# Splitting the final FFN's down-projection, residual and output store of the last batch by token tile

A Trainium2 kernel in raw Bass, reviewed for correctness before it was run.

## The reference

~~~python
import numpy as np
import jax
import jax.numpy as jnp
def _softmax(x, axis=-1):
    return jax.nn.softmax(x, axis=axis)
def _gelu(x):
    return jax.nn.gelu(x, approximate=True)
def _silu(x):
    return jax.nn.silu(x)
def _sigmoid(x):
    return jax.nn.sigmoid(x)
def _layernorm(x, axis=-1, eps=1e-05):
    m = jnp.mean(x, axis=axis, keepdims=True)
    v = jnp.var(x, axis=axis, keepdims=True)
    return (x - m) / jnp.sqrt(v + eps)
def _scatter_add(tgt, idx, src, axis=0):
    return tgt.at[idx].add(src)
def _segment_sum(src, seg, n):
    return jax.ops.segment_sum(src, seg, n)
kernel_name = 'mk_macaron_d1_jaxref_r8_60d043'
def setup_inputs(seed: int=0):
    np.random.seed(seed)
    _w = jnp.asarray
    def _L0_attn_setup():
        import jax, jax.numpy as jnp
        import numpy as np
        B, N, DIM = (2, 256, 256)
        HEADS, DIM_HEAD, GQA = (16, 64, 4)
        KV_HEADS = HEADS // GQA
        DIM_INNER = HEADS * DIM_HEAD
        KV_INNER = KV_HEADS * DIM_HEAD
        THETA = 10000.0
        def _rotate_half(t):
            t1, t2 = jnp.split(t, 2, axis=-1)
            return jnp.concatenate([-t2, t1], axis=-1)
        key = jax.random.key(seed)
        k1, k2, k3 = jax.random.split(key, 3)
        x = jax.random.normal(k1, (B, N, DIM), dtype=jnp.float32)
        gamma = jnp.ones((DIM,), dtype=jnp.float32)
        w_qkv = jax.random.normal(k2, (DIM, DIM_INNER + 2 * KV_INNER), dtype=jnp.float32) * DIM ** (-0.5)
        w_out = jax.random.normal(k3, (DIM_INNER, DIM), dtype=jnp.float32) * DIM_INNER ** (-0.5)
        return {'x': x, 'gamma': gamma, 'w_qkv': w_qkv, 'w_out': w_out}
    _L0_attn_in = _L0_attn_setup()
    def _L0_ffn_setup():
        import jax, jax.numpy as jnp
        import numpy as np
        DIM_IN = 256
        DIM_HIDDEN = 1024
        key = jax.random.key(seed)
        k_x, k_g, k_u, k_d = jax.random.split(key, 4)
        s_in = 1.0 / np.sqrt(DIM_IN)
        s_hid = 1.0 / np.sqrt(DIM_HIDDEN)
        x = jax.random.normal(k_x, (4, 256, DIM_IN), dtype=jnp.float32)
        w_gate = jax.random.uniform(k_g, (DIM_HIDDEN, DIM_IN), jnp.float32, -s_in, s_in)
        w_up = jax.random.uniform(k_u, (DIM_HIDDEN, DIM_IN), jnp.float32, -s_in, s_in)
        w_down = jax.random.uniform(k_d, (DIM_IN, DIM_HIDDEN), jnp.float32, -s_hid, s_hid)
        return {'x': x, 'w_gate': w_gate, 'w_up': w_up, 'w_down': w_down}
    _L0_ffn_in = _L0_ffn_setup()
    _d = {'L0_attn_x': _L0_attn_in['x'], 'L0_attn_gamma': _L0_attn_in['gamma'], 'L0_attn_w_qkv': _L0_attn_in['w_qkv'], 'L0_attn_w_out': _L0_attn_in['w_out'], 'L0_ffn_w_gate': _L0_ffn_in['w_gate'], 'L0_ffn_w_up': _L0_ffn_in['w_up'], 'L0_ffn_w_down': _L0_ffn_in['w_down']}
    _x0 = _d['L0_attn_x']
    _d['L0_attn_x'] = jax.random.normal(jax.random.fold_in(jax.random.key(seed), 1), (8, 256, 256), dtype=_x0.dtype)
    del _x0
    return _d
def reference(L0_attn_x, L0_attn_gamma, L0_attn_w_qkv, L0_attn_w_out, L0_ffn_w_gate, L0_ffn_w_up, L0_ffn_w_down):
    def _L0_attn_ref(x, gamma, w_qkv, w_out):
        import jax, jax.numpy as jnp
        import numpy as np
        B, N, DIM = (2, 256, 256)
        HEADS, DIM_HEAD, GQA = (16, 64, 4)
        KV_HEADS = HEADS // GQA
        DIM_INNER = HEADS * DIM_HEAD
        KV_INNER = KV_HEADS * DIM_HEAD
        THETA = 10000.0
        def _rotate_half(t):
            t1, t2 = jnp.split(t, 2, axis=-1)
            return jnp.concatenate([-t2, t1], axis=-1)
        b, n, _ = x.shape
        norm = jnp.linalg.norm(x, axis=-1, keepdims=True)
        x_n = x / jnp.maximum(norm, 1e-12) * DIM ** 0.5 * gamma
        qkv = (x_n @ w_qkv).reshape(b, n, HEADS + 2 * KV_HEADS, DIM_HEAD)
        q = qkv[..., :HEADS, :]
        k = qkv[..., HEADS:HEADS + KV_HEADS, :]
        v = qkv[..., HEADS + KV_HEADS:, :]
        pos = jnp.arange(n, dtype=jnp.float32)
        inv_freq = THETA ** (-(jnp.arange(0, DIM_HEAD, 2, dtype=jnp.float32) / DIM_HEAD))
        freqs = pos[:, None] * inv_freq[None, :]
        rot = jnp.concatenate([freqs, freqs], axis=-1)[:, None, :]
        cos, sin = (jnp.cos(rot), jnp.sin(rot))
        q = q * cos + _rotate_half(q) * sin
        k = k * cos + _rotate_half(k) * sin
        k = jnp.tile(k, (1, 1, GQA, 1))
        v = jnp.tile(v, (1, 1, GQA, 1))
        q = q * DIM_HEAD ** (-0.5)
        sim = jnp.einsum('bihd,bjhd->bhij', q, k)
        causal_mask = jnp.triu(jnp.ones((n, n), dtype=bool), 1)
        sim = jnp.where(causal_mask, -jnp.finfo(sim.dtype).max, sim)
        attn = jax.nn.softmax(sim, axis=-1)
        out = jnp.einsum('bhij,bjhd->bihd', attn, v)
        out = out.reshape(b, n, DIM_INNER)
        return out @ w_out
    def _L0_ffn_ref(x, w_gate, w_up, w_down):
        import jax, jax.numpy as jnp
        import numpy as np
        DIM_IN = 256
        DIM_HIDDEN = 1024
        gate = jnp.einsum('bsd,hd->bsh', x, w_gate)
        up = jnp.einsum('bsd,hd->bsh', x, w_up)
        gated = jax.nn.silu(gate) * up
        return jnp.einsum('bsh,dh->bsd', gated, w_down)
    x = L0_attn_x
    x = x + 0.5 * _L0_ffn_ref(_layernorm(x, axis=-1), L0_ffn_w_gate, L0_ffn_w_up, L0_ffn_w_down)
    x = x + _L0_attn_ref(_layernorm(x, axis=-1), L0_attn_gamma, L0_attn_w_qkv, L0_attn_w_out)
    x = x + 0.5 * _L0_ffn_ref(_layernorm(x, axis=-1), L0_ffn_w_gate, L0_ffn_w_up, L0_ffn_w_down)
    return x
_drawn_inputs = setup_inputs
def setup_inputs(seed=0):
    import zlib
    import numpy as np
    out = dict(_drawn_inputs(seed))
    spreads = {'L0_attn_gamma': (1.0, 0.2)}
    factors = {}
    for name, (base, spread) in spreads.items():
        noise = np.random.default_rng([zlib.crc32(name.encode()), seed]).standard_normal(out[name].shape)
        drawn = base * np.exp(spread * noise) if base else spread * noise
        out[name] = jnp.asarray(drawn.astype(out[name].dtype))
    for name, factor in factors.items():
        out[name] = (out[name] * factor).astype(out[name].dtype)
    return out
~~~

## The kernel before

This version passed the check below.

Parts that the change does not touch are left out, as marked.

~~~python
import numpy as np
import concourse.bass as bass
from concourse import mybir
from contextlib import ExitStack
F32 = mybir.dt.float32
F32R = mybir.dt.float32r
ALU = mybir.AluOpType
ACT = mybir.ActivationFunctionType
BATCH, SEQ, DIM = 8, 256, 256
HEADS, KV_HEADS, DH = 16, 4, 64
GROUP = HEADS // KV_HEADS
HID = 1024
P = 128
NT = SEQ // P
KC = DIM // P
QKV = (HEADS + 2 * KV_HEADS) * DH
PAIRS = HID // (2 * P)
OC = HEADS * DH // P
MASKED = -3.0e38
EPS = 1e-5
NORM_MIN = 1e-12
GROUPS = NT * KV_HEADS
def key_blocks(n):
    return n // KV_HEADS + 1
TRANSPOSES = dict(opening=22, turn=21, ending=20)
TILE0_DONE = dict(opening=(5, 6, 7), turn=(2, 4, 3), ending=(1, 2, 3))
class Turn:
    def __init__(self, per_turn):
        self.per_turn, self.now = per_turn, None
    def at(self, semaphore, count):
        if self.now is None:
            return max(count, 0)
        per_turn = self.per_turn[semaphore.name]
        assert count > 0 and per_turn
        return (self.now - 1) * per_turn + count
    def apart(self, engine, semaphore, count):
        value = self.at(semaphore, count)
        return value if self.now is None else engine.to_reg(value)
def tally(**kinds):
    return {kind: 0 for kind in kinds}
# ... lines 41 to 44 left out
JOBS = dict(T=TRANSPOSES["turn"], Q=6, S=GROUPS, V=GROUPS, OT=GROUPS // 2, Y=NT, F=2 * PAIRS, D=2, LN=3, X=1)
def build(nc, x, w_gate, w_up, w_down, w_qkv, w_out, gamma, rope, mask, eye, out):
    ctx = ExitStack()
    with ctx:
        def sb(name, shape, dt=F32):
            return ctx.enter_context(nc.sbuf_tensor(name, shape, dt))
        raised = {}
        def sig(name, per_turn=0):
            semaphore = ctx.enter_context(nc.semaphore(name))
# ... lines 54 to 56 left out
        up_w = [sb(f"up_{s}", [P, KC, HID], F32R) for s in ("hi", "lo")]
        down_w = [sb(f"down_{s}", [P, HID // P, DIM], F32R) for s in ("hi", "lo")]
        qkv_w = [sb(f"qkv_{s}", [P, KC, QKV], F32R) for s in ("hi", "lo")]
        out_w = [sb(f"out_{s}", [P, OC, DIM], F32R) for s in ("hi", "lo")]
        gamma_sb = sb("gamma_sb", [P, KC])
        rope_sb = sb("rope_sb", [P, NT, 2, DH])
        mask_sb = sb("mask_sb", [P, SEQ])
        eye_sb = sb("eye_sb", [P, P])
        exponent = sb("exponent", [P, 2, NT])
        x_in = sb("x_in", [P, NT, DIM])
        x1_next = sb("x1_next", [P, NT, DIM])
        x1 = sb("x1", [P, NT, DIM])
        x2 = sb("x2", [P, NT, DIM])
        y_out = sb("y_out", [P, NT, DIM])
        xn = sb("xn", [P, NT, DIM])
        xf_t = [sb(f"xf_t_{s}", [P, KC, SEQ], F32R) for s in ("hi", "lo")]
        xa_t = [sb(f"xa_t_{s}", [P, KC, SEQ], F32R) for s in ("hi", "lo")]
# ... lines 74 to 82 left out
        k_rot = sb("k_rot", [P, KV_HEADS, 2, DH])
        q_t = sb("q_t", [P, NT, HEADS, P], F32R)
        k_t = sb("k_t", [P, KV_HEADS, 2, SEQ], F32R)
        v_halves = sb("v_halves", [P, NT, KV_HEADS, 2 * DH], F32R)
        probs = sb("probs", [P, 4, GROUP, SEQ])
        neg_max = sb("neg_max", [P, 4, GROUP])
        row_sum = sb("row_sum", [P, 4, GROUP])
        inv_sum = sb("inv_sum", [P, 4, GROUP])
        with nc.sbuf_tensor("rope_c", [P, 2, 8, DH], F32) as rope_c:
            with nc.sbuf_tensor("rope_s", [P, 2, 8, DH], F32) as rope_s:
                pass
        p_odd = [sb(f"p_odd_{s}", [P, NT, GROUP * P], F32R) for s in ("hi", "lo")]
        p_even = [sb(f"p_even_{s}", [P, NT, GROUP * P], F32R) for s in ("hi", "lo")]
        p_t = [p_even, p_odd]
        o_sums = sb("o_sums", [P, GROUP * P])
        o_t = [sb(f"o_t_{s}", [P, NT, 2, GROUP, P], F32R) for s in ("hi", "lo")]
        bank = [ctx.enter_context(nc.psum_tensor(f"bank{i}", [P, 512], F32)) for i in range(8)]
        Q_BANKS, S_BANKS, Y_BANKS, T_BANKS = (0, 1, 4), (0, 1), (0, 1), (2, 3)
        O_BANK, G_BANK, U_BANK, D_BANK = 4, 5, 6, 7
        def t_bank(c):
            return bank[T_BANKS[(c["T"] - c["T0"]) % 2]]
        eye_in, gamma_in, rope_in = sig("eye_in"), sig("gamma_in"), sig("rope_in")
        w_in = [sig(f"w_in{i}") for i in range(4)]
        w_hi, w_lo, w_lo_pool = sig("w_hi"), sig("w_lo"), sig("w_lo_pool")
        exponents_set, zeros_set = sig("exponents_set"), sig("zeros_set")
        x0_loaded, x_loaded = sig("x0_loaded"), sig("x_loaded", 16)
        x_sent = sig("x_sent", 16)
        x1_kept = sig("x1_kept", 1)
        ln_var = sig("ln_var", JOBS["LN"])
        ln_pow = sig("ln_pow", JOBS["LN"])
        xn_ready = sig("xn_ready", JOBS["LN"])
        t_ready, t_hi, t_lo = (sig(n, JOBS["T"]) for n in ("t_ready", "t_hi", "t_lo"))
        q_ready = sig("q_ready", 6)
        rope_mul, rope_sum = sig("rope_mul", 6), sig("rope_sum", 6)
        v_done = sig("v_done", NT)
        s_ready, s_used = sig("s_ready", 2 * GROUPS), sig("s_used", 2 * GROUPS)
        low_copied, low_masked = (sig(n, 2 * KV_HEADS) for n in ("low_copied", "low_masked"))
        e_done, r_done, p_done = (sig(n, GROUPS) for n in ("e_done", "r_done", "p_done"))
        o_ready, o_small, o_sum = (sig(n, JOBS["V"]) for n in ("o_ready", "o_small", "o_sum"))
        o_hi, o_lo = (sig(n, JOBS["OT"]) for n in ("o_hi", "o_lo"))
        y_ready, y_used = sig("y_ready", NT), sig("y_used", NT)
        g_ready, u_ready, th_done, gate_used, mul_done, h_hi, h_lo, dn_done = (
            sig(n, JOBS["F"]) for n in
            ("g_ready", "u_ready", "th_done", "gate_used", "mul_done", "h_hi", "h_lo", "dn_done"))
        d_used = sig("d_used", JOBS["D"])
        DVE_OWN = 3 * 2 + 4 + NT
        dve_own = sig("dve_own", DVE_OWN)
        def piece(w, dst, part, k=None):
            return w[part], [d[part] for d in dst], k
        every, width = slice(None), QKV // 2
        halves = [slice(0, HID // 2), slice(HID // 2, HID)]
        chunk_halves = [slice(0, HID // P // 2), slice(HID // P // 2, HID // P)]
        pieces = [piece(w, dst, (every, every, h)) for h in halves for w, dst in ((w_gate, gate_w), (w_up, up_w))]
        pieces += [piece(w_down, down_w, (every, h, every)) for h in chunk_halves]
        pieces += [piece(w_qkv, qkv_w, (every, slice(k, k + 1), slice(i, i + width)), k)
                   for k in range(KC) for i in (0, width)]
        pieces += [piece(w_out, out_w, (every, h, every)) for h in chunk_halves]
        W_GATE_UP, W_QKV, W_ALL = 4, 6 + 2 * KC, len(pieces)
        ON_POOL = [i for i in range(W_GATE_UP, W_ALL) if pieces[i][2] is None]
        def lo_done(i):
            before = sum(j <= i for j in ON_POOL)
            return (w_lo_pool, before) if i in ON_POOL else (w_lo, i + 1 - before)
        def stage(i):
            _, a, n = pieces[i][0].shape
# ... lines 147 to 149 left out
        def _(sp):
            turn = Turn(raised)
            def rows(array, m):
                return array[bass.ds(m, 1)].rearrange("o (t p) d -> p (o t) d", p=P)
            sp.dma_start(x2[:], rows(x, 0)).then_inc(x0_loaded, 16)
            for i, (src, _, _) in enumerate(pieces):
                if i >= 4:
                    sp.wait_ge(*lo_done(i - 4))
                sp.dma_start(stage(i), src).then_inc(w_in[i % 4], 16)
                if i == 0:
                    sp.dma_start(eye_sb[:], eye).then_inc(eye_in, 16)
                    sp.dma_start(gamma_sb[:], gamma).then_inc(gamma_in, 16)
                if i == W_GATE_UP - 1:
                    sp.dma_start(x_in[:], rows(x, 1)).then_inc(x_loaded, 16)
                if i == W_QKV - 1:
                    sp.dma_start(rope_sb[:], rope).then_inc(rope_in, 16)
                    sp.dma_start(mask_sb[:], mask).then_inc(x_sent, 16)
            sp.wait_ge(d_used, turn.at(d_used, 2))
            sp.dma_start(x_in[:], rows(x, 2)).then_inc(x_loaded, 16)
            with sp.Fori(1, BATCH - 2) as turn.now:
                sp.wait_ge(d_used, turn.at(d_used, 3))
                sp.dma_start(x_in[:], rows(x, turn.now + 2)).then_inc(x_loaded, 16)
                sp.wait_ge(d_used, turn.at(d_used, 4))
                sp.dma_start(rows(out, turn.now - 1), y_out[:]).then_inc(x_sent, 16)
            turn.now = None
            used = 2 + 2 * (BATCH - 3)
            for m, more in ((BATCH - 3, 2), (BATCH - 2, 3), (BATCH - 1, 4)):
                sp.wait_ge(d_used, turn.at(d_used, used + more))
                sp.dma_start(rows(out, m), y_out[:]).then_inc(x_sent, 16)
            sp.wait_ge(x_sent, turn.at(x_sent, 16 + 16 * BATCH))
        @block.gpsimd
        def _(pool):
            turn, per_turn = Turn(raised), dict(T=JOBS["T"], Q=JOBS["Q"], S=JOBS["S"], F=JOBS["F"], LN=JOBS["LN"],
                                                OT=JOBS["OT"], LM=2 * KV_HEADS)
            c = tally(**per_turn, T0=0)
            nc.gpsimd.memset(exponent[:, 0], -0.5).then_inc(exponents_set, 1)
            nc.gpsimd.memset(exponent[:, 1], 0.5).then_inc(exponents_set, 1)
            pool.wait_ge(exponents_set, turn.at(exponents_set, 2))
            def split_lo(i):
                pool.wait_ge(w_hi, turn.at(w_hi, i + 1))
                _, dst, _ = pieces[i]
                nc.gpsimd.tensor_tensor(dst[1], stage(i), dst[0].bitcast(F32), ALU.subtract).then_inc(w_lo_pool, 1)
            def powers():
                pool.wait_ge(ln_var, turn.at(ln_var, c["LN"] + 1))
                nc.gpsimd.tensor_tensor(power_out[:], power_in[:], exponent[:], ALU.pow
                                        ).then_inc(ln_pow, 1)
                c["LN"] += 1
            def rope_add(part, t, i):
                slot = c["Q"] % 2
                pool.wait_ge(rope_mul, turn.at(rope_mul, c["Q"] + 1))
                pool.wait_ge(t_ready, turn.at(t_ready, c["T0"] + (TILE0_DONE[part][i] if t else 0)))
                if i < 2:
                    nc.gpsimd.tensor_tensor(
                        q_rot[:, i], rope_c[:, slot].rearrange("p h d -> p (h d)"),
                        rope_s[:, slot].rearrange("p h d -> p (h d)"), ALU.add).then_inc(rope_sum, 1)
                else:
                    for copy in range(2):
                        last = nc.gpsimd.tensor_tensor(
                            k_rot[:, :, copy, :], rope_c[:, slot, 0:KV_HEADS],
                            rope_s[:, slot, 0:KV_HEADS], ALU.add)
                    last.then_inc(rope_sum, 1)
                c["Q"] += 1
            def low_mask():
                n, pair = c["LM"] // 2 % KV_HEADS, c["LM"] % 2
                pool.wait_ge(low_copied, turn.at(low_copied, c["LM"] + 1))
                part = probs[:, n, 2 * pair:2 * pair + 2, 0:P]
                nc.gpsimd.tensor_tensor(part, part, mask_sb[:, SEQ - P:].unsqueeze(1).broadcast_to([P, 2, P]), ALU.add
                                        ).then_inc(low_masked, 1)
                c["LM"] += 1
            def normalise():
# ... lines 220 to 222 left out
                nc.gpsimd.tensor_tensor(
                    part, part, inv_sum[:, slot].unsqueeze(2).broadcast_to([P, GROUP, keys]),
                    ALU.mult).then_inc(p_done, 1)
                c["S"] += 1
            def hidden_lo():
                slot = c["F"] % 2
                pool.wait_ge(h_hi, turn.at(h_hi, c["F"] + 1))
                pool.wait_ge(dn_done, turn.at(dn_done, c["F"] - 1))
                nc.gpsimd.tensor_tensor(
                    hid_lo[:, slot].rearrange("p c n -> p (c n)"), hid[:, slot],
# ... lines 233 to 246 left out
            rope_add("opening", 0, 2), hidden_lo(), rope_add("opening", 1, 0), rope_add("opening", 1, 1)
            pool.wait_ge(x_sent, turn.at(x_sent, 16))
            low_mask(), low_mask(), rope_add("opening", 1, 2), low_mask(), low_mask(), normalise(), low_mask()
            low_mask(), low_mask(), low_mask(), normalise(), hidden_lo(), normalise(), normalise(), normalise()
# ... lines 251 to 273 left out
        def _(act):
            turn, per_turn = Turn(raised), dict(T=JOBS["T"], S=JOBS["S"], V=JOBS["V"], OT=JOBS["OT"], F=JOBS["F"],
                                                H=JOBS["F"], Y=JOBS["Y"], D=JOBS["D"], LC=2 * KV_HEADS)
# ... lines 277 to 308 left out
            def keep_x1():
                act.wait_ge(y_used, turn.at(y_used, c["Y"]))
                act.wait_ge(d_used, turn.at(d_used, c["D"]))
                nc.scalar.activation(x1[:], x1_next[:], ACT.Copy).then_inc(x1_kept, 1)
# ... lines 313 to 329 left out
            def small_half(n):
# ... lines 331 to 334 left out
                rows, other = slice(DH * odd, DH * odd + DH), slice(DH - DH * odd, 2 * DH - DH * odd)
                nc.scalar.activation(o_sums[rows], bank[O_BANK][other], ACT.Copy).then_inc(o_small, 1)
                c["V"] += 1
            def outputs_hi():
# ... lines 339 to 350 left out
            def hidden_hi():
                slot = c["H"] % 2
                act.wait_ge(mul_done, turn.at(mul_done, c["H"] + 1))
                act.wait_ge(dn_done, turn.at(dn_done, c["H"] - 1))
                nc.scalar.activation(hid_hi[:, slot].rearrange("p c n -> p (c n)"), hid[:, slot], ACT.Copy
                                     ).then_inc(h_hi, 1)
# ... lines 357 to 395 left out
        def _(dve):
            turn, per_turn = Turn(raised), dict(T=JOBS["T"], Q=JOBS["Q"], S=JOBS["S"], R=JOBS["S"], V=JOBS["V"],
                                         Y=JOBS["Y"], F=JOBS["F"], D=JOBS["D"], LN=JOBS["LN"], X=1, A=1, W=1,
# ... lines 399 to 404 left out
            def split_lo(i):
# ... lines 406 to 408 left out
                nc.vector.scalar_tensor_tensor(out=dst[1], in0=stage(i), scalar=scale, in1=dst[0].bitcast(F32),
                                               op0=ALU.mult, op1=ALU.subtract).then_inc(w_lo, 1)
            def statistics(src):
                for t in range(NT):
                    last = nc.vector.bn_stats(stats[:, t], src[:, t])
# ... lines 414 to 422 left out
                nc.vector.tensor_scalar(power_in[:, 0], mean_var[:, :, 1], EPS, None, ALU.add)
                nc.vector.tensor_copy(power_in[:, 1], mean_var[:, :, 1]).then_inc(ln_var, 1)
            def first_statistics():
                dve.wait_ge(x_loaded, turn.at(x_loaded, 16 * (c["X"] + 1)))
                statistics(x_in)
                c["X"] += 1
            def attention_statistics():
                dve.wait_ge(d_used, turn.at(d_used, c["D"]))
                statistics(x1_next)
            def second_statistics(src):
                dve.wait_ge(y_used, turn.at(y_used, c["Y"]))
                statistics(src)
            def normal_rows(src, unit=False):
                dve.wait_ge(ln_pow, turn.at(ln_pow, c["LN"] + 1))
                dve.wait_ge(t_ready, turn.at(t_ready, c["T"]))
# ... lines 438 to 452 left out
                c["LN"] += 1
            def lo(dst, src, hi):
                dve.wait_ge(t_hi, turn.at(t_hi, c["T"] + 1))
                nc.vector.tensor_tensor(dst, src, hi.bitcast(F32), ALU.subtract).then_inc(t_lo, 1)
                c["T"] += 1
            def x_lo(dst):
# ... lines 459 to 475 left out
            def rope_products(t, i):
# ... lines 477 to 483 left out
                for s in range(2):
                    to, of = slice(half * s, half * s + half), slice(half - half * s, DH - half * s)
                    last = nc.vector.tensor_tensor(rope_s[:, slot, 0:heads, to], src[:, :, of],
                                                   rope_sb[:, t, 1, to].unsqueeze(1).broadcast_to([P, heads, half]),
                                                   ALU.mult)
                last.then_inc(rope_mul, 1)
                c["Q"] += 1
                if i == 2:
                    vals = b[:, KV_HEADS * DH:2 * KV_HEADS * DH].rearrange("p (a e d) -> p a e d", a=2, e=2)
                    pair = v_halves[:, t].rearrange("p (a e) (s d) -> p a (e s) d", a=2, s=2)
                    settle(nc.vector.tensor_copy(pair[:, :, 0:4:3], vals))
                    nc.vector.tensor_tensor(pair[:, :, 1:3], vals, pair[:, :, 0:4:3].bitcast(F32), ALU.subtract
                                            ).then_inc(v_done, 1)
            def mask_max(pair):
                slot, keys = c["S"] % 4, P * key_blocks(c["S"] % GROUPS)
                n = c["S"] % GROUPS
                second_tile = n >= KV_HEADS
                semaphore = s_ready if second_tile else low_masked
                count = 2 * c["S"] if second_tile else c["S"] // GROUPS * 2 * KV_HEADS + 2 * n
                value = turn.apart(dve, semaphore, count + pair + 1)
                if turn.now is not None:
                    dve.wait_ge(eye_in, 16)
                dve.wait_ge(semaphore, value)
                for g in range(2 * pair, 2 * pair + 2):
                    part = probs[:, slot, g, 0:keys]
                    last = nc.vector.tensor_tensor_reduce(
                        part, bank[S_BANKS[pair]][:, g % 2 * SEQ:g % 2 * SEQ + keys],
                        mask_sb[:, SEQ - keys:SEQ] if second_tile else part, -DH ** -0.5, 3.4e38, ALU.add, ALU.min,
                        neg_max[:, slot, g:g + 1])
                last.then_inc(s_used, 1)
                c["S"] += pair
            def inverse():
                slot = c["R"] % 4
                dve.wait_ge(e_done, turn.at(e_done, c["R"] + 1))
                nc.vector.reciprocal(inv_sum[:, slot], row_sum[:, slot]).then_inc(r_done, 1)
                c["R"] += 1
            def add_large_half(n):
                rows = slice(DH * (n % 2), DH * (n % 2) + DH)
                dve.wait_ge(o_small, turn.at(o_small, c["V"] + 1))
                nc.vector.tensor_tensor(o_sums[rows], o_sums[rows], bank[O_BANK][rows], ALU.add).then_inc(o_sum, 1)
                c["V"] += 1
            def attention_residual(dst, t):
                dve.wait_ge(y_ready, turn.at(y_ready, c["Y"] + 1))
                dve.wait_ge(x1_kept, turn.at(x1_kept, c["Y"] // NT + 1))
                dve.wait_ge(d_used, turn.at(d_used, c["D"]))
                nc.vector.tensor_tensor(dst[:, t], bank[Y_BANKS[t]][:, 0:DIM], x1[:, t], ALU.add
                                        ).then_inc(y_used, 1)
                c["Y"] += 1
            def gate_product():
                slot = c["F"] % 2
                dve.wait_ge(th_done, turn.at(th_done, c["F"] + 1))
                nc.vector.scalar_tensor_tensor(out=hid[:, slot], in0=hid[:, slot], scalar=1.0, in1=bank[G_BANK][:],
                                               op0=ALU.add, op1=ALU.mult).then_inc(gate_used, 1)
            def up_product():
                slot = c["F"] % 2
                dve.wait_ge(u_ready, turn.at(u_ready, c["F"] + 1))
                dve.wait_ge(gate_used, turn.at(gate_used, c["F"] + 1))
                nc.vector.tensor_tensor(hid[:, slot], hid[:, slot], bank[U_BANK][:], ALU.mult
                                        ).then_inc(mul_done, 1)
                c["F"] += 1
            def ffn_residual(dst, src):
                dve.wait_ge(dn_done, turn.at(dn_done, PAIRS * (c["D"] + 1)))
                if dst is x1_next:
                    dve.wait_ge(x1_kept, turn.at(x1_kept, c["A"]))
                    c["A"] += 1
                else:
                    dve.wait_ge(x_sent, turn.at(x_sent, 16 + 16 * c["W"]))
                    c["W"] += 1
                nc.vector.scalar_tensor_tensor(
                    out=dst[:].rearrange("p t d -> p (t d)"), in0=bank[D_BANK][:], scalar=0.25,
                    in1=src[:].rearrange("p t d -> p (t d)"), op0=ALU.mult, op1=ALU.add
                ).then_inc(d_used, 1)
                c["D"] += 1
            nc.vector.memset(o_sums[:], 0.0).then_inc(zeros_set, 1)
            c["T0"] = -1
            dve.wait_ge(x0_loaded, turn.at(x0_loaded, 16))
            statistics(x2), normal_rows(x2), split_lo(0), x_lo(xf_t), split_lo(1), first_statistics()
            gate_product(), up_product(), split_lo(2), gate_product(), split_lo(3), up_product(), split_lo(6)
            gate_product(), up_product(), split_lo(7), gate_product(), up_product(), normal_rows(x_in), split_lo(8)
            x_lo(xf_t), split_lo(9), ffn_residual(x1_next, x2), attention_statistics(), gate_product(), up_product()
            normal_rows(x1_next, True), x_lo(xa_t), gate_product(), up_product()
            dve.wait_ge(rope_in, turn.at(rope_in, 16))
            rope_products(0, 0), rope_products(0, 1), rope_products(0, 2), rope_products(1, 0), q_lo(0, 0)
            rope_products(1, 1), q_lo(0, 1), k_lo(0), gate_product(), rope_products(1, 2), mask_max(0), mask_max(1)
            q_lo(1, 1), up_product(), mask_max(0), inverse(), mask_max(1), q_lo(1, 0), mask_max(0), mask_max(1)
            k_lo(1), p_lo(0, 0), inverse(), mask_max(0), mask_max(1), inverse(), mask_max(0), mask_max(1)
            add_large_half(0), p_lo(1, 0), mask_max(0), inverse(), mask_max(1), inverse(), add_large_half(1)
            p_lo(2, 0), mask_max(0), mask_max(1), gate_product(), inverse(), mask_max(0), p_lo(3, 0), up_product()
            inverse(), add_large_half(2), p_lo(4, 1), p_lo(4, 0), add_large_half(3), mask_max(1), p_lo(5, 1)
            p_lo(5, 0), inverse(), add_large_half(4), p_lo(6, 1), p_lo(6, 0), ffn_residual(x1_next, x_in)
            add_large_half(5), p_lo(7, 0), attention_statistics(), p_lo(7, 1), add_large_half(6)
            normal_rows(x1_next, True), attention_residual(x2, 0), add_large_half(7), x_lo(xa_t)
            attention_residual(x2, 1)
            before = dict(c)
            with dve.Fori(1, BATCH - 1) as turn.now:
                c["T0"] = c["T"]
                first_statistics(), rope_products(0, 0), rope_products(0, 1), normal_rows(x_in), rope_products(0, 2)
                x_lo(xf_t), rope_products(1, 0), q_lo(0, 0), gate_product(), second_statistics(x2), up_product()
                k_lo(0), q_lo(0, 1), gate_product(), rope_products(1, 1), up_product(), mask_max(0)
                rope_products(1, 2), mask_max(1), gate_product(), up_product(), mask_max(0), normal_rows(x2)
                q_lo(1, 0), mask_max(1), mask_max(0), q_lo(1, 1), inverse(), gate_product(), mask_max(1), inverse()
                x_lo(xf_t), up_product(), mask_max(0), k_lo(1), mask_max(1), inverse(), gate_product(), p_lo(0, 0)
                mask_max(0), inverse(), mask_max(1), p_lo(1, 0), add_large_half(0), mask_max(0), up_product()
                inverse(), mask_max(1), add_large_half(1), p_lo(2, 0), mask_max(0), p_lo(3, 0), gate_product()
                mask_max(1), up_product(), inverse(), add_large_half(2), mask_max(0), p_lo(4, 1), p_lo(4, 0)
                inverse(), ffn_residual(x1_next, x_in), add_large_half(3), mask_max(1), gate_product(), p_lo(5, 1)
                p_lo(5, 0), up_product(), add_large_half(4), inverse(), p_lo(6, 1), gate_product(), p_lo(6, 0)
                add_large_half(5), up_product(), attention_statistics(), p_lo(7, 1), p_lo(7, 0), add_large_half(6)
                normal_rows(x1_next, True), add_large_half(7), x_lo(xa_t), ffn_residual(y_out, x2)
                attention_residual(x2, 0), attention_residual(x2, 1)
            turn.now = None
            after_loop(c, before, per_turn, BATCH - 2)
            c["T0"] = c["T"]
            second_statistics(x2), rope_products(0, 0), rope_products(0, 1), normal_rows(x2), rope_products(0, 2)
            q_lo(0, 0), q_lo(0, 1), rope_products(1, 0), k_lo(0), rope_products(1, 1), x_lo(xf_t), mask_max(0)
            mask_max(1), rope_products(1, 2), mask_max(0), mask_max(1), q_lo(1, 0), inverse(), q_lo(1, 1)
            mask_max(0), inverse(), k_lo(1), mask_max(1), gate_product(), p_lo(0, 0), up_product(), mask_max(0)
            inverse(), mask_max(1), p_lo(1, 0), add_large_half(0), mask_max(0), mask_max(1), inverse(), mask_max(0)
            gate_product(), add_large_half(1), mask_max(1), inverse(), mask_max(0), p_lo(2, 0), mask_max(1)
            p_lo(3, 0), inverse(), mask_max(0), add_large_half(2), mask_max(1), inverse(), p_lo(4, 0)
            add_large_half(3), p_lo(4, 1), up_product(), p_lo(5, 1), inverse(), p_lo(5, 0), add_large_half(4)
            gate_product(), p_lo(6, 1), add_large_half(5), p_lo(6, 0), up_product(), p_lo(7, 1), p_lo(7, 0)
            add_large_half(6), add_large_half(7), attention_residual(x_in, 0), gate_product()
            attention_residual(x_in, 1), second_statistics(x_in), up_product(), normal_rows(x_in), x_lo(xf_t)
            gate_product(), up_product(), ffn_residual(y_out, x2), gate_product(), up_product(), gate_product()
            up_product(), gate_product(), up_product(), ffn_residual(y_out, x_in)
        @block.tensor
        def _(pe):
            turn, per_turn = Turn(raised), dict(T=JOBS["T"], Q=JOBS["Q"], S=JOBS["S"], O=JOBS["V"], Y=JOBS["Y"],
                                        F=JOBS["F"], DN=JOBS["F"], D=JOBS["D"], LN=JOBS["LN"], V=NT,
                                        last0=JOBS["T"], last1=JOBS["T"])
            c = tally(**per_turn, T0=0, P0=0, Q0=0, O0=0, qk0=0, qk1=0, ff=0, xa=0, p0=0, p1=0)
            def product(dst, a, b, start, stop, shared=False):
                for i, (x, y) in enumerate(((0, 0), (0, 1), (1, 0))):
                    last = nc.tensor.matmul(dst, a[x], b[y], start=start and i == 0, stop=stop and i == 2,
                                            skip_group_check=shared)
                return last
            def transposes(blocks):
                last_use = f"last{(c['T'] - c['T0']) % 2}"
                pe.wait_ge(t_lo, turn.at(t_lo, c[last_use]))
                for i, block_in in enumerate(blocks):
                    last = nc.tensor.transpose(t_bank(c)[:, i * P:i * P + P], block_in, eye_sb[:])
                last.then_inc(t_ready, 1)
                c["T"] += 1
# ... lines 628 to 633 left out
            def q_transposes(part, t, i):
                pe.wait_ge(rope_sum, turn.at(rope_sum, c["Q0"] + 3 * t + i + 1))
                if i < 2:
                    transposes([q_rot[:, i, a * P:a * P + P] for a in range(4)])
                else:
                    transposes([k_rot[:, j].rearrange("p c d -> p (c d)") for j in range(KV_HEADS)])
                assert t or TILE0_DONE[part][i] == c["T"] - c["T0"]
                c[f"qk{t}"] = c["T"]
            def qkv(t, i):
                if t == 0 and i == 0:
                    pe.wait_ge(t_lo, turn.at(t_lo, c["xa"]))
                if t == 0 and i < 2:
                    pe.wait_ge(y_used, turn.at(y_used, c["Y"] - 1 + i))
                elif t == 1 and i < 2:
                    pe.wait_ge(rope_mul, turn.at(rope_mul, c["Q"] - 2))
                elif t == 1:
                    pe.wait_ge(v_done, turn.at(v_done, c["V"]))
                rows = slice(t * P, t * P + P)
                for k in range(KC):
                    last = product(bank[Q_BANKS[i]][:], [x[:, k, rows] for x in xa_t],
                                   [w[:, k, 512 * i:512 * i + 512] for w in qkv_w], k == 0, k == KC - 1)
                last.then_inc(q_ready, 1)
                c["Q"] += 1
                c["V"] += i == 2
            def scores(pair):
# ... lines 659 to 661 left out
                if n == 0:
                    pe.wait_ge(rope_mul, turn.at(rope_mul, c["Q0"] + 4 + pair))
                else:
                    pe.wait_ge(s_used, turn.at(s_used, 2 * c["S"] - 1 + pair))
                for g in range(2 * pair, 2 * pair + 2):
                    dst = bank[S_BANKS[pair]][:, g % 2 * SEQ:g % 2 * SEQ + SEQ]
                    if t == 0:
                        last = nc.tensor.matmul(dst, q_t[:, t, KV_HEADS * g + j, :], k_t[:, j, :, 0:P],
                                                start=True, stop=True)
                        continue
                    for s in range(2):
# ... lines 673 to 682 left out
            def values(n):
                t, j = n // KV_HEADS, n % KV_HEADS
                pe.wait_ge(t_lo, turn.at(t_lo, c[f"p{n % 2}"]))
                if n == 0:
                    pe.wait_ge(v_done, turn.at(v_done, c["V"]))
                else:
                    pe.wait_ge(o_sum, turn.at(o_sum, c["O"]))
                for kb in range(t + 1):
                    for s in range(2):
                        last = nc.tensor.matmul(bank[O_BANK][:], v_halves[:, kb, j], p_t[n % 2][s][:, kb],
                                                start=kb == 0 and s == 0, stop=kb == t and s == 1)
                last.then_inc(o_ready, 1)
                c["O"] += 1
            def projection(t, jp):
# ... lines 697 to 699 left out
                for k in range(jp, OC, 2):
                    last = product(bank[Y_BANKS[t]][:, 0:DIM], [o[:, t, jp, k // 2] for o in o_t],
                                   [w[:, k] for w in out_w], k == 0, k == OC - 1)
                if jp:
                    last.then_inc(y_ready, 1)
                    c["Y"] += 1
            def hidden_product(weight, b):
                for h in range(2):
                    cols = slice((2 * (c["F"] % PAIRS) + h) * P, (2 * (c["F"] % PAIRS) + h + 1) * P)
                    for k in range(KC):
                        last = product(bank[b][:, h * SEQ:h * SEQ + SEQ], [w[:, k, cols] for w in weight],
                                       [x[:, k] for x in xf_t], k == 0, k == KC - 1)
                return last
            def gate():
                pe.wait_ge(t_lo, turn.at(t_lo, c["ff"]))
                pe.wait_ge(gate_used, turn.at(gate_used, c["F"]))
                hidden_product(gate_w, G_BANK).then_inc(g_ready, 1)
            def up():
                pe.wait_ge(mul_done, turn.at(mul_done, c["F"]))
                hidden_product(up_w, U_BANK).then_inc(u_ready, 1)
                c["F"] += 1
            def down():
                p, slot = c["DN"] % PAIRS, c["DN"] % 2
                pe.wait_ge(h_lo, turn.at(h_lo, c["DN"] + 1))
                if p == 0:
                    pe.wait_ge(d_used, turn.at(d_used, c["D"]))
                for t in range(NT):
                    for h in range(2):
                        last = product(bank[D_BANK][:, t * DIM:t * DIM + DIM],
                                       [x[:, slot, h, t * P:t * P + P] for x in (hid_hi, hid_lo)],
                                       [w[:, 2 * p + h] for w in down_w],
                                       p == 0 and t == 0 and h == 0, p == PAIRS - 1 and t == NT - 1 and h == 1,
                                       shared=True)
                last.then_inc(dn_done, 1)
                c["DN"] += 1
                if p == PAIRS - 1:
                    c["D"] += 1
            pe.wait_ge(zeros_set, turn.at(zeros_set, 1))
            for _ in range(3):
                nc.tensor.matmul(bank[G_BANK][:], o_sums[:, 0:P], o_sums[:], start=True, stop=True)
            c["T0"] = -1
            pe.wait_ge(eye_in, turn.at(eye_in, 16))
            x_transposes("ff")
            pe.wait_ge(w_lo, turn.at(w_lo, 1))
            gate()
            pe.wait_ge(w_lo, turn.at(w_lo, 2))
            up(), gate(), up()
            pe.wait_ge(w_lo, turn.at(w_lo, 3))
            gate()
            pe.wait_ge(w_lo_pool, turn.at(w_lo_pool, 1))
            down()
            pe.wait_ge(w_lo, turn.at(w_lo, 4))
# ... lines 752 to 766 left out
            before = dict(c)
            with pe.Fori(1, BATCH - 1) as turn.now:
                c["T0"], c["P0"], c["Q0"], c["O0"], c["xa"] = c["T"], c["S"], c["Q"], c["O"], c["T"]
                qkv(0, 0), qkv(0, 1), qkv(0, 2), qkv(1, 0), x_transposes("ff"), q_transposes("turn", 0, 0)
# ... lines 771 to 780 left out
            turn.now = None
            after_loop(c, before, per_turn, BATCH - 2)
            c["T0"], c["P0"], c["Q0"], c["O0"], c["xa"] = c["T"], c["S"], c["Q"], c["O"], c["T"]
            qkv(0, 0), qkv(0, 1), qkv(0, 2), q_transposes("ending", 0, 0), q_transposes("ending", 0, 1), qkv(1, 0)
# ... lines 785 to 794 left out
_INS = ["x", "w_gate", "w_up", "w_down", "w_qkv", "w_out", "gamma", "rope", "mask", "eye"]
# ... lines 796 to 803 left out
def kernel(L0_attn_x, L0_attn_gamma, L0_attn_w_qkv, L0_attn_w_out, L0_ffn_w_gate, L0_ffn_w_up, L0_ffn_w_down):
# ... lines 805 to 820 left out
    args = [nc.dram_tensor(f"in_{n}", given[n].shape, F32, kind="ExternalInput").ap() for n in _INS]
    out = nc.dram_tensor("out_0", (BATCH, SEQ, DIM), F32, kind="ExternalOutput").ap()
# ... lines 823 to 826 left out
~~~

## The change

The kernel's tail is serial: the last down-projection finishes both token tiles, one residual covers both, then one store sends the batch. The change accumulates the two tiles of the very last FFN in separate PSUM banks. The residual and the store of tile 0 can then run while the tensor engine finishes tile 1. Two new semaphores, `tile_done` and `tile_out`, carry the per-tile hand-offs, and the rest of the pipeline keeps its counts.

~~~diff
--- before.py
+++ after.py
@@ -97,9 +97,9 @@
         o_sums = sb("o_sums", [P, GROUP * P])
         o_t = [sb(f"o_t_{s}", [P, NT, 2, GROUP, P], F32R) for s in ("hi", "lo")]
         bank = [ctx.enter_context(nc.psum_tensor(f"bank{i}", [P, 512], F32)) for i in range(8)]
         Q_BANKS, S_BANKS, Y_BANKS, T_BANKS = (0, 1, 4), (0, 1), (0, 1), (2, 3)
-        O_BANK, G_BANK, U_BANK, D_BANK = 4, 5, 6, 7
+        O_BANK, G_BANK, U_BANK, D_BANK, LAST_BANK = 4, 5, 6, 7, 0
         def t_bank(c):
             return bank[T_BANKS[(c["T"] - c["T0"]) % 2]]
         eye_in, gamma_in, rope_in = sig("eye_in"), sig("gamma_in"), sig("rope_in")
         w_in = [sig(f"w_in{i}") for i in range(4)]
@@ -124,8 +124,9 @@
         g_ready, u_ready, th_done, gate_used, mul_done, h_hi, h_lo, dn_done = (
             sig(n, JOBS["F"]) for n in
             ("g_ready", "u_ready", "th_done", "gate_used", "mul_done", "h_hi", "h_lo", "dn_done"))
         d_used = sig("d_used", JOBS["D"])
+        tile_done, tile_out = sig("tile_done"), sig("tile_out")
         DVE_OWN = 3 * 2 + 4 + NT
         dve_own = sig("dve_own", DVE_OWN)
         def piece(w, dst, part, k=None):
             return w[part], [d[part] for d in dst], k
@@ -172,12 +173,15 @@
                 sp.wait_ge(d_used, turn.at(d_used, 4))
                 sp.dma_start(rows(out, turn.now - 1), y_out[:]).then_inc(x_sent, 16)
             turn.now = None
             used = 2 + 2 * (BATCH - 3)
-            for m, more in ((BATCH - 3, 2), (BATCH - 2, 3), (BATCH - 1, 4)):
+            for m, more in ((BATCH - 3, 2), (BATCH - 2, 3)):
                 sp.wait_ge(d_used, turn.at(d_used, used + more))
                 sp.dma_start(rows(out, m), y_out[:]).then_inc(x_sent, 16)
-            sp.wait_ge(x_sent, turn.at(x_sent, 16 + 16 * BATCH))
+            for t in range(NT):
+                sp.wait_ge(tile_out, turn.at(tile_out, t + 1))
+                sp.dma_start(rows(out, BATCH - 1)[:, t], y_out[:, t]).then_inc(x_sent, 16)
+            sp.wait_ge(x_sent, turn.at(x_sent, 16 + 16 * (BATCH + 1)))
         @block.gpsimd
         def _(pool):
             turn, per_turn = Turn(raised), dict(T=JOBS["T"], Q=JOBS["Q"], S=JOBS["S"], F=JOBS["F"], LN=JOBS["LN"],
                                                 OT=JOBS["OT"], LM=2 * KV_HEADS)
@@ -553,8 +557,15 @@
                     out=dst[:].rearrange("p t d -> p (t d)"), in0=bank[D_BANK][:], scalar=0.25,
                     in1=src[:].rearrange("p t d -> p (t d)"), op0=ALU.mult, op1=ALU.add
                 ).then_inc(d_used, 1)
                 c["D"] += 1
+            def last_residual(src, t):
+                dve.wait_ge(tile_done, turn.at(tile_done, t + 1))
+                if t == 0:
+                    dve.wait_ge(x_sent, turn.at(x_sent, 16 + 16 * c["W"]))
+                nc.vector.scalar_tensor_tensor(
+                    out=y_out[:, t], in0=bank[LAST_BANK if t else D_BANK][:, t * DIM:t * DIM + DIM], scalar=0.25, in1=src[:, t],
+                    op0=ALU.mult, op1=ALU.add).then_inc(tile_out, 1)
             nc.vector.memset(o_sums[:], 0.0).then_inc(zeros_set, 1)
             c["T0"] = -1
             dve.wait_ge(x0_loaded, turn.at(x0_loaded, 16))
             statistics(x2), normal_rows(x2), split_lo(0), x_lo(xf_t), split_lo(1), first_statistics()
@@ -605,9 +616,9 @@
             gate_product(), p_lo(6, 1), add_large_half(5), p_lo(6, 0), up_product(), p_lo(7, 1), p_lo(7, 0)
             add_large_half(6), add_large_half(7), attention_residual(x_in, 0), gate_product()
             attention_residual(x_in, 1), second_statistics(x_in), up_product(), normal_rows(x_in), x_lo(xf_t)
             gate_product(), up_product(), ffn_residual(y_out, x2), gate_product(), up_product(), gate_product()
-            up_product(), gate_product(), up_product(), ffn_residual(y_out, x_in)
+            up_product(), gate_product(), up_product(), last_residual(x_in, 0), last_residual(x_in, 1)
         @block.tensor
         def _(pe):
             turn, per_turn = Turn(raised), dict(T=JOBS["T"], Q=JOBS["Q"], S=JOBS["S"], O=JOBS["V"], Y=JOBS["Y"],
                                         F=JOBS["F"], DN=JOBS["F"], D=JOBS["D"], LN=JOBS["LN"], V=NT,
@@ -720,18 +731,24 @@
                 c["F"] += 1
             def down():
                 p, slot = c["DN"] % PAIRS, c["DN"] % 2
                 pe.wait_ge(h_lo, turn.at(h_lo, c["DN"] + 1))
+                ends = c["DN"] // PAIRS == 2 * BATCH - 1
                 if p == 0:
                     pe.wait_ge(d_used, turn.at(d_used, c["D"]))
+                if p == 0 and ends:
+                    pe.wait_ge(y_used, turn.at(y_used, c["Y"]))
                 for t in range(NT):
                     for h in range(2):
-                        last = product(bank[D_BANK][:, t * DIM:t * DIM + DIM],
+                        first, final = p == 0 and h == 0, p == PAIRS - 1 and h == 1
+                        last = product(bank[LAST_BANK if ends and t else D_BANK][:, t * DIM:t * DIM + DIM],
                                        [x[:, slot, h, t * P:t * P + P] for x in (hid_hi, hid_lo)],
                                        [w[:, 2 * p + h] for w in down_w],
-                                       p == 0 and t == 0 and h == 0, p == PAIRS - 1 and t == NT - 1 and h == 1,
-                                       shared=True)
-                last.then_inc(dn_done, 1)
+                                       first and (ends or t == 0), final and (ends or t == NT - 1), shared=True)
+                    if c["DN"] == BATCH * JOBS["F"] - 1:
+                        last.then_inc(tile_done, 1)
+                if c["DN"] < BATCH * JOBS["F"] - 1:
+                    last.then_inc(dn_done, 1)
                 c["DN"] += 1
                 if p == PAIRS - 1:
                     c["D"] += 1
             pe.wait_ge(zeros_set, turn.at(zeros_set, 1))
~~~

## The check

The check is the build for the chip, then a run in the instruction-level simulator with its race detector on. The run must end, and the outputs must be finite and agree with the reference within bounds. The ways it can end:

A. it passes
B. a data race: two accesses to the same memory (SBUF, PSUM or DRAM) that nothing orders, a PSUM bank conflict among them
C. a semaphore race: a wait that different increments can meet, or an increment or clear that is not ordered with a wait and can change what the wait sees
D. deadlock or hang: instructions wait on each other for ever, whether the build finds the cycle, the simulator stops, or the run times out
E. NaN or inf turns up in an output or on the way
F. wrong values: finite, but they differ from the reference by more than the check allows
G. a read of memory that was never written or still holds another tile's data, or an access out of bounds
H. the build refuses the kernel: no space, an operand or instruction that the hardware rules do not allow, or a check of the builder such as low-precision accumulation
I. the chip stops the program with an error

## The review, before the run

**Which calls take the new path.** `PAIRS` is 4 and `JOBS["F"]` is 8. The opening issues 8 downs, the loop 6×8 and the ending 8, which makes 64. `DN` is in the tensor engine's `per_turn`, so after the loop it is the absolute 56. `c["DN"] // PAIRS == 2 * BATCH - 1` holds for 60..63 only. While the loop body is traced, `DN` is about 8..15, so neither `ends` nor the `== 63` test can fire there.

**Bank 0 reuse (least trusted place).** `LAST_BANK` 0 is also `Q_BANKS[0]`, `S_BANKS[0]` and `Y_BANKS[0]`. Its last earlier write is the batch-7 projection, and its last reader is `attention_residual(x_in, 0)`. The new `pe.wait_ge(y_used, turn.at(y_used, c["Y"]))` waits for 16, which covers both residuals. Earlier `mask_max` reads precede them in DVE order, and the ScalarE score copies reach DVE through `low_copied` and `low_masked`. All attention work of batch 7 must finish before the input of this FFN exists, so nothing else touches bank 0 during `DN` 60..63. The wait cannot deadlock, because DVE issues both residuals before `normal_rows(x_in)`, on which these downs depend.

**D_BANK.** At `DN` 60 the tensor engine waits `d_used >= 15`. The increments are 2 + 12 + 1, the last from `ffn_residual(y_out, x2)`. During `DN` 63, DVE reads bank 7 after `tile_done >= 1` while the tensor engine writes bank 0, so the banks differ and there is no collision. The increment sits on the last tile-0 matmul, and no later matmul writes bank 7.

**Accumulation flags.** With `ends`, each tile starts at `p == 0, h == 0` and stops at `p == 3, h == 1` in its own bank. As the Trainium skill's PSUM page states, a first matmul clears the written-bits of its whole bank, on the 32-partition quadrants that it writes. With two banks, neither start disturbs the other tile. Without `ends`, the expressions reduce to the old ones. Columns agree: `t*DIM` is used by both writer and reader.

**`dn_done`.** It now ends at 63. The largest remaining waits are `c["H"] - 1` = 62, `c["F"] - 1` = 62, and 60 in `ffn_residual`. Nothing visible needs 64.

**`d_used`.** It now ends at 15. SP waits for 14 (m=5) and 15 (m=6), the tensor engine at most for 15. The old wait for 16 is gone with its store.

**`tile_done` and `tile_out`.** Each has one producer that increments twice in program order, and waits for 1 and 2. All uses fall where `turn.now` is None, so the zero `per_turn` does not matter.

**`y_out` and `x_sent`.** DVE's `c["W"]` is 7, so `last_residual` at t=0 waits for 128: the mask plus outputs 0..6. No later `x_sent` DMA can have been issued, since SP needs `tile_out` first. Tile 1 follows in DVE order. DVE may write `y_out[:, 1]` while the DMA reads `y_out[:, 0]`, but these are disjoint bytes. The final count is 16 + 7×16 + 2×16 = 160, which equals `16 + 16 * (BATCH + 1)`. Both tile DMAs share `x_sent`, but the only wait after them needs the full total, so no partial mixture can meet it.

**Shapes and legality.** `rows(out, BATCH - 1)[:, t]` is [128, 256], matching `y_out[:, t]`, and the two DRAM ranges are disjoint. The residual has one PSUM and one SBUF tensor input. Each matmul carries at most one increment.

**DVE's own ordering.** `x_in` was written by `attention_residual`. `second_statistics(x_in)` has already waited on `y_used`, so the later read is ordered. The earlier write of `y_out` is ordered through SP's store and `x_sent`.

**Numerics.** The scale 0.25, the residual source and the order of products within each tile are unchanged.

The remaining doubt is omitted code: a wait for a 64th `dn_done` or a 16th `d_used`. The old version's dependencies give no reason for one.

A 93%, B 2%, C 1%, D 2%, E 0%, F 1%, G 0%, H 1%, I 0%

Forecast: A.

## The result

The version passed the check. It also gave the right result on a Trainium2 chip.

## An earlier try

An earlier version of this change failed with a data race:

~~~text
PsumBankConflict: PSUM bank conflict (core 0): DVE READ(bank7) and the earlier PE WRITE(bank7) both use PSUM bank 7, partitions 0-31, and nothing orders them: the earlier instruction is PE instruction #4227 and engine DVE is only synchronized with PE instructions through #4221. Two engines may not access one 2048-byte PSUM bank within the same 32-partition quadrant at the same time, reads included and whether or not their bytes overlap (here partitions 0-127 on PE and 0-127 on DVE): the bank is one single-ported RAM per partition and the hardware does not arbitrate. On trn2 the NEFF runs to completion and NRT reports TRAINIUM_NC_ERROR_TYPE_PSUM_COLLISION (NRT_EXEC_COMPLETED_WITH_ERR, code 1004), a colliding read can return corrupted data and a colliding Activation or DVE write is mostly dropped; measured for every pairing of a PE write, an Activation read or write and a DVE read or write in one block, clean across quadrants and across banks. Order the two with a semaphore wait, or put them on different banks. (neuron-cc's scheduler fences such pairs, in a pass concourse does not run; Tile serializes the accesses to each PSUM bank.)
[cut]
~~~

From that version to this one:

~~~diff
--- before.py
+++ after.py
@@ -92,19 +92,19 @@
             with nc.sbuf_tensor("rope_s", [P, 2, 8, DH], F32) as rope_s:
                 pass
         p_odd = [sb(f"p_odd_{s}", [P, NT, GROUP * P], F32R) for s in ("hi", "lo")]
         p_even = [sb(f"p_even_{s}", [P, NT, GROUP * P], F32R) for s in ("hi", "lo")]
         p_t = [p_even, p_odd]
         o_sums = sb("o_sums", [P, GROUP * P])
         o_t = [sb(f"o_t_{s}", [P, NT, 2, GROUP, P], F32R) for s in ("hi", "lo")]
         bank = [ctx.enter_context(nc.psum_tensor(f"bank{i}", [P, 512], F32)) for i in range(8)]
         Q_BANKS, S_BANKS, Y_BANKS, T_BANKS = (0, 1, 4), (0, 1), (0, 1), (2, 3)
-        O_BANK, G_BANK, U_BANK, D_BANK = 4, 5, 6, 7
+        O_BANK, G_BANK, U_BANK, D_BANK, LAST_BANK = 4, 5, 6, 7, 0
         def t_bank(c):
             return bank[T_BANKS[(c["T"] - c["T0"]) % 2]]
         eye_in, gamma_in, rope_in = sig("eye_in"), sig("gamma_in"), sig("rope_in")
         w_in = [sig(f"w_in{i}") for i in range(4)]
         w_hi, w_lo, w_lo_pool = sig("w_hi"), sig("w_lo"), sig("w_lo_pool")
         exponents_set, zeros_set = sig("exponents_set"), sig("zeros_set")
         x0_loaded, x_loaded = sig("x0_loaded"), sig("x_loaded", 16)
         x_sent = sig("x_sent", 16)
         x1_kept = sig("x1_kept", 1)
@@ -557,19 +557,19 @@
                     out=dst[:].rearrange("p t d -> p (t d)"), in0=bank[D_BANK][:], scalar=0.25,
                     in1=src[:].rearrange("p t d -> p (t d)"), op0=ALU.mult, op1=ALU.add
                 ).then_inc(d_used, 1)
                 c["D"] += 1
             def last_residual(src, t):
                 dve.wait_ge(tile_done, turn.at(tile_done, t + 1))
                 if t == 0:
                     dve.wait_ge(x_sent, turn.at(x_sent, 16 + 16 * c["W"]))
                 nc.vector.scalar_tensor_tensor(
-                    out=y_out[:, t], in0=bank[D_BANK][:, t * DIM:t * DIM + DIM], scalar=0.25, in1=src[:, t],
+                    out=y_out[:, t], in0=bank[LAST_BANK if t else D_BANK][:, t * DIM:t * DIM + DIM], scalar=0.25, in1=src[:, t],
                     op0=ALU.mult, op1=ALU.add).then_inc(tile_out, 1)
             nc.vector.memset(o_sums[:], 0.0).then_inc(zeros_set, 1)
             c["T0"] = -1
             dve.wait_ge(x0_loaded, turn.at(x0_loaded, 16))
             statistics(x2), normal_rows(x2), split_lo(0), x_lo(xf_t), split_lo(1), first_statistics()
             gate_product(), up_product(), split_lo(2), gate_product(), split_lo(3), up_product(), split_lo(6)
             gate_product(), up_product(), split_lo(7), gate_product(), up_product(), normal_rows(x_in), split_lo(8)
             x_lo(xf_t), split_lo(9), ffn_residual(x1_next, x2), attention_statistics(), gate_product(), up_product()
             normal_rows(x1_next, True), x_lo(xa_t), gate_product(), up_product()
@@ -726,27 +726,30 @@
                 pe.wait_ge(gate_used, turn.at(gate_used, c["F"]))
                 hidden_product(gate_w, G_BANK).then_inc(g_ready, 1)
             def up():
                 pe.wait_ge(mul_done, turn.at(mul_done, c["F"]))
                 hidden_product(up_w, U_BANK).then_inc(u_ready, 1)
                 c["F"] += 1
             def down():
                 p, slot = c["DN"] % PAIRS, c["DN"] % 2
                 pe.wait_ge(h_lo, turn.at(h_lo, c["DN"] + 1))
+                ends = c["DN"] // PAIRS == 2 * BATCH - 1
                 if p == 0:
                     pe.wait_ge(d_used, turn.at(d_used, c["D"]))
+                if p == 0 and ends:
+                    pe.wait_ge(y_used, turn.at(y_used, c["Y"]))
                 for t in range(NT):
                     for h in range(2):
-                        last = product(bank[D_BANK][:, t * DIM:t * DIM + DIM],
+                        first, final = p == 0 and h == 0, p == PAIRS - 1 and h == 1
+                        last = product(bank[LAST_BANK if ends and t else D_BANK][:, t * DIM:t * DIM + DIM],
                                        [x[:, slot, h, t * P:t * P + P] for x in (hid_hi, hid_lo)],
                                        [w[:, 2 * p + h] for w in down_w],
-                                       p == 0 and t == 0 and h == 0, p == PAIRS - 1 and t == NT - 1 and h == 1,
-                                       shared=True)
+                                       first and (ends or t == 0), final and (ends or t == NT - 1), shared=True)
                     if c["DN"] == BATCH * JOBS["F"] - 1:
                         last.then_inc(tile_done, 1)
                 if c["DN"] < BATCH * JOBS["F"] - 1:
                     last.then_inc(dn_done, 1)
                 c["DN"] += 1
                 if p == PAIRS - 1:
                     c["D"] += 1
             pe.wait_ge(zeros_set, turn.at(zeros_set, 1))
             for _ in range(3):
~~~

## Which parts matter

Each of these was run through the same check:

- the change without its part at lines 176 to 179 (from `for m, more in ((BATCH - 3, 2), (BATCH - 2, 3), (BATCH - 1, 4)):`) of the kernel before: deadlocked ("DeadlockException: Deadlock detected! / simulate(): machine quiescent with 5 timeline(s) still parked — deadlock: /   core 0 I-114: parked on SemWait { wait: SyncWait { sync_type: semaphore, id: 148, ant_name: Some("d_used"), wait_mode: sem_ge_imm, wait_value: Some(16), wait_reg: None }, receive_overhead_ns: 0 }")
- the change without its part at lines 724 to 733 (from `if p == 0:`) of the kernel before: deadlocked ("DeadlockException: Deadlock detected! / simulate(): machine quiescent with 5 timeline(s) still parked — deadlock: /   core 0 I-114: parked on SemWait { wait: SyncWait { sync_type: semaphore, id: 150, ant_name: Some("tile_out"), wait_mode: sem_ge_imm, wait_value: Some(1), wait_reg: None }, receive_overhead_ns: 0 }")

## Why

**Two banks for two tiles.** The change lets DVE read tile 0 while PE still multiplies for tile 1. In the last `down()`, `last.then_inc(tile_done, 1)` follows the last tile-0 matmul, and DVE starts after `dve.wait_ge(tile_done, turn.at(tile_done, t + 1))` with t = 0. Tile 1 then goes to `bank[LAST_BANK if ends and t else D_BANK]`, which is bank 0, while DVE reads bank 7.

The earlier try decides this point. It had the same semaphores but kept both tiles in bank 7, in disjoint column halves, and the detector reported a conflict there. DVE was "only synchronized with PE instructions through #4221", while the conflicting write was #4227. The gap of six agrees with tile 1's two values of `h` times three matmuls in `product`. Disjoint columns do not help, since the rule goes by bank and 32-partition quadrant.

**Bank 0 is free by then.** Its last user before `DN` 60 is the batch-7 projection, read by `attention_residual(x_in, 0)`. The new `pe.wait_ge(y_used, turn.at(y_used, c["Y"]))` asks for 16: two in the opening, twelve in the loop, two in the ending. The older wait on `h_lo` also leads back through `h_hi` and `mul_done` to DVE work that follows those residuals. Whether the check would pass without the `y_used` wait was not run.

**Start flags follow the banks.** The flag is `first and (ends or t == 0)`. Ordinary trips keep one start for the shared bank 7, and the last four downs start each tile in its own bank. Starting both tiles in the shared bank would clear tile 0's written-bits, so tile 0's next product would overwrite its partial sum (not run; the Trainium skill's PSUM page states the rule).

**The hand-off has to change on SP and PE as well as on DVE.** Two runs with a part left out show this for SP and PE.

- Without the SP part, SP keeps the old store, which waits for `used + more` = 12 + 4 = 16 on `d_used`. DVE's code now ends in `last_residual`, which raises `tile_out`, so `d_used` stops at 2 + 12 + 1 = 15. The run deadlocked with a wait on `d_used` for 16.
- Without the PE part, the last `down()` raises `dn_done` as before, and nothing raises `tile_done`. By the code, DVE's last two calls wait for `tile_done`. SP's two final stores stand after its batch-6 store and wait for `tile_out`, which only those calls raise. The run deadlocked with a wait on `tile_out` for 1. Both cases are a missing increment, not a cycle of engines.

**The last buffer and its count.** Before writing `y_out`, DVE waits for `x_sent` at 16 + 16 × 7 = 128: the mask load and seven stores. SP cannot issue another store before `tile_out`, so no later increment can fill that count. The two tile stores bring the total to 160, which equals `16 + 16 * (BATCH + 1)`.

**`dn_done` may stop at 63.** The largest printed waits ask for 62 in `hidden_hi` and `hidden_lo`, and 60 in `ffn_residual`. The run ended, so no wait in the omitted lines needs a 64th.

Not settled: whether the `y_used` wait is needed, and how much time the split saves. No timing is shown.

## On a chip

A simulator pass does not by itself show what the silicon does; here a run on a Trainium2 chip also gave the right result, as stated above. The Trainium skill's PSUM page says that wrong start flags give wrong numbers with no error on the chip, while a bank collision is reported as an error when the run ends and can also return wrong data, near the edge of the overlap even without the error. No speed on the chip is shown.

## The review in hindsight

The forecast was right. The deciding step was the D_BANK paragraph: "DVE reads bank 7 after `tile_done >= 1` while the tensor engine writes bank 0, so the banks differ and there is no collision." This is exactly where the earlier try failed, with bank 7 on both sides.

The bank-0 paragraph was the needed second half. It named the last reader and tied it to `y_used` at 16. It also observed that the FFN's input cannot exist before the attention work is done, so the wait is not the only order.

The counts of 15 for `d_used` and 128 and 160 for `x_sent` agree with the printed lines, and the run with the SP part left out parked on `d_used` for 16. The remaining doubt, a wait for a 64th `dn_done` or a 16th `d_used` in omitted code, was stated as a doubt and the run closed it.

## What to carry to other kernels

When a result is split so that a consumer starts on one part while the producer continues, give the parts different PSUM banks or different 32-partition quadrants; disjoint columns of one bank in the same quadrant still collide, as the earlier try did. Then check who last read or wrote the borrowed bank, and give each bank its own start flag. When a step moves from one semaphore to another, recount the old semaphore's final value against every remaining wait and check that the new one has a producer; the two runs with a part left out each deadlocked on one of these.
